# A change to a kernel

A Trainium2 kernel in raw Bass. Each change is traced through the code before it is run; then its result is given, and at the end why.

## The inputs

From the reference program:

~~~python
kernel_name = 'mk_flamingo_gated_d1_seqx_r8_c1d5ba'
~~~

The reference program's inputs, by name, type and shape:

~~~text
x: float32 [16, 128, 128]
ctx_768: float32 [16, 77, 96]
g_xattn: float32 [1]
g_ffn: float32 [1]
L0_xattn_Wq: float32 [128, 128]
L0_xattn_bq: float32 [128]
L0_xattn_Wkv: float32 [256, 96]
L0_xattn_bkv: float32 [256]
L0_xattn_Wo: float32 [128, 128]
L0_xattn_bo: float32 [128]
L0_ffn_Wg: float32 [4, 128, 4]
L0_ffn_bg: float32 [4, 4]
L0_ffn_W1: float32 [4, 128, 512]
L0_ffn_b1: float32 [4, 512]
L0_ffn_W2: float32 [4, 512, 128]
L0_ffn_b2: float32 [4, 128]
~~~

## The kernel

This version passes the check below. Parts that the changes do not touch are left out, as marked.

~~~python
from contextlib import ExitStack
import concourse.bass as bass
from concourse import mybir
P = 128
F32 = mybir.dt.float32
F32R = mybir.dt.float32r
BF16 = mybir.dt.bfloat16
ALU = mybir.AluOpType
ACT = mybir.ActivationFunctionType
AX = mybir.AxisListType
EPS = 1e-5
def flamingo_gated_block(
    nc: bass.Bass,
    x: bass.AP,
    ctx_in: bass.AP,
    g_xattn: bass.AP,
    g_ffn: bass.AP,
    Wq: bass.AP,
    bq: bass.AP,
    Wkv: bass.AP,
    bkv: bass.AP,
    Wo: bass.AP,
# ... lines 23 to 30 left out
):
    B, L, D = x.shape
    M, C = ctx_in.shape[1:]
    ROUNDS, _, E = Wg.shape
    F = W1.shape[2]
    H = 16
    DH = D // H
    SCALE = float(DH) ** -0.5
    HQ = 32 // DH
    NQ = P // 32
    N = B * L
    CH = 512
    NC = N // CH
    TC = CH // P
    NF = F // P
    STEPS = ROUNDS * NC
    HM = HQ * M
    PAIRS = STEPS // 2
    TP = 2 * TC
    UNITS = STEPS * E
    GATE_OPS = 11
    assert L == P and D == P and H == HQ * NQ and N % CH == 0 and F == NF * P and B % TC == 0 and NC == 4
    assert M <= P and C <= P and TC * M <= CH and F == CH and NF == 4 and STEPS == B
    KC = 3
    RP = -(-HM // KC)
# ... lines 56 to 65 left out
    PG = NQ * KC // 3
    with ExitStack() as stack:
        def sb(name, shape, dt=F32):
            return stack.enter_context(nc.sbuf_tensor(name, shape, dt))
        def sem(name):
            return stack.enter_context(nc.semaphore(name))
        ps = stack.enter_context(nc.psum_tensor("ps", [P, 8, CH], F32))
# ... lines 73 to 75 left out
        before = sb("before", [P, E, E])
        after = sb("after", [P, E, E])
# ... lines 78 to 80 left out
        NCOL = E * NF + E + 3
# ... lines 82 to 137 left out
        def early(name, shape, dt=F32):
            return attention.enter_context(nc.sbuf_tensor(name, shape, dt))
# ... lines 140 to 158 left out
        cw_d = nc.dram_tensor("cw_rows", (2, TP * E, P), F32).ap()
# ... lines 160 to 170 left out
        headmask_ready = sem("headmask_ready")
        tg_ready = sem("tg_ready")
        fill_done = sem("fill_done")
        v_ld = [sem(f"v_ld{c}") for c in range(NC)]
        bn_step = sem("bn_step")
        mv_ready = sem("mv_ready")
        veps_ready = sem("veps_ready")
        rstd_ready = sem("rstd_ready")
        xn_first = sem("xn_first")
        xn_ready = sem("xn_ready")
        bv_wide = sem("bv_wide")
        bo_gated = sem("bo_gated")
        xadd_done = sem("xadd_done")
        job_mm = sem("job_mm")
        job_act = sem("job_act")
        job_dve = sem("job_dve")
        q_hi_done = sem("q_hi_done")
        k_stage = sem("k_stage")
        w_hi = sem("w_hi")
        w_split = sem("w_split")
        scores_done = sem("scores_done")
        least_done = sem("least_done")
        exp_done = sem("exp_done")
        pv_done = sem("pv_done")
        den_done = sem("den_done")
        rden_done = sem("rden_done")
        rw_done = sem("rw_done")
        rT_done = sem("rT_done")
        rT_moved = sem("rT_moved")
        oT_ready = sem("oT_ready")
        wo_done = sem("wo_done")
        x1_done = sem("x1_done")
        wg_split = sem("wg_split")
        xt_done = sem("xt_done")
        cur_ready = sem("cur_ready")
        x_hi_done = sem("x_hi_done")
        x_split = sem("x_split")
        logits_done = sem("logits_done")
        gate_step = sem("gate_step")
        th_done = sem("th_done")
        wgt_done = sem("wgt_done")
        cw_ready = sem("cw_ready")
        cwT_done = sem("cwT_done")
        cwT_moved = sem("cwT_moved")
        cw_st = sem("cw_st")
        cwb_ld = [sem(f"cwb_ld{c}") for c in range(NC)]
        w1_done = sem("w1_done")
        gelu_done = sem("gelu_done")
        hi_done = sem("hi_done")
        lo_done = sem("lo_done")
        y_done = sem("y_done")
        y_read = sem("y_read")
        added = sem("added")
        fin_mm = sem("fin_mm")
        fin_done = sem("fin_done")
        SC = 0
        TB = 4
        YB = 4
        FIN = (6, 7, 6, 7)
        def acc(b):
            return ps[:, 6 + b % 2, :]
        jobs = {}
        last_on = {}
        readers = {"act": [], "dve": [], "router": [], "cwT": []}
        def job(key, reader, bank):
            jobs[key] = (len(jobs), reader, len(readers[reader]) + 1, bank, last_on.get(bank))
            readers[reader].append(key)
            last_on[bank] = key
        job("W", "act", 0)
        job("COLS", "act", 1)
        job(("CTX", 0), "act", 2)
        job(("K", 0), "act", 3)
        job(("V", 0), "act", 7)
        job(("XN", 0), "act", 4)
        job(("Q", 0), "dve", 5)
        job("BO", "dve", 6)
        XT_AT = (8, 12)
        def between(b):
            c, r = b // TC + 1, b % TC
            first, second = [], []
            if c < NC:
                first += [[(("CTX", c), "act")], [(("XN", c), "act")], [], []][r]
                second += [[(("K", c), "act")], [(("Q", c), "dve")], [(("V", c), "act")], []][r]
            if b in XT_AT:
                second.append((("XT", XT_AT.index(b)), "act"))
            if b == B - 2:
                second.append((("LG", 0), "router"))
            return first, second
        turn = [0]
        def next_job(key, reader):
            job(key, reader, TB + turn[0] % 2)
            turn[0] += 1
        for b in range(B):
            first, second = between(b)
            next_job(("PT", b, 0), "act")
            for key, reader in first:
                next_job(key, reader)
            next_job(("PT", b, 1), "act")
            next_job(("PT", b, 2), "act")
            for key, reader in second:
                next_job(key, reader)
        next_job(("CWT", 0), "cwT")
        next_job(("XT", 2), "act")
        def moved(eng, key):
            reader, n = jobs[key][1:3]
            if reader == "act":
                eng.wait_ge(job_act, n)
            elif reader == "dve":
                eng.wait_ge(job_dve, n)
            elif reader == "router":
                eng.wait_ge(gate_step, 2)
            else:
                eng.wait_ge(cwT_moved, 1)
        def written(eng, key):
            eng.wait_ge(job_mm, jobs[key][0] + 1)
        def bank(key):
            return ps[:, jobs[key][3], :]
        LN = [(0, 0), (0, 1), (0, 2), (0, 3), (1, 0), (1, 1), (1, 2), (1, 3)]
        POOL_LN = {4: (0, 2), 6: (0, 3), 7: (1, 0), 11: (1, 1), 15: (1, 2)}
        def LG(q):
            return bank(("LG", 0))[:, 0:TP * 2 * E] if q == 0 else ps[:, 6, 0:TP * 2 * E]
        def CWT(q):
            return bank(("CWT", 0))[0:TP * E, 0:P] if q == 0 else ps[0:TP * E, 7, 0:P]
        WP = E * F // 8
        W_AT = (2, 3, 5, 8, 9, 10, 12, 13)
        def router_at(u):
            q = u // (2 * E) + 1
            at = u % (2 * E)
            late = 1 if q == 1 else 0
            if q >= PAIRS:
                return q, False, False, False, False, False
            return (q, at == 1 + 2 * late, at == 2 + 2 * late, at == 3 + 2 * late, at == 3 + 2 * late,
                    at == 5 + late)
        x_v = x.rearrange("b l d -> l b d")
        out_v = out.rearrange("b l d -> l b d")
        kv_v = Wkv.rearrange("(h t d) c -> t h d c", h=H, t=2)
        bkv_v = bkv.rearrange("(h t d) -> t h d", h=H, t=2)
        block = stack.enter_context(nc.Block())
        @block.sync
        def _(sp):
            def load_x(c):
                sp.dma_start(x_sb[:, TC * c:TC * c + TC, :],
                             x_v[:, TC * c:TC * c + TC, :]).then_inc(x_in[c], 16)
            load_x(0)
            sp.dma_start(wq_in[:, :], Wq).then_inc(wproj_ld, 16)
            sp.dma_start(wk_in[:, :], kv_v[0].rearrange("h d c -> h d c")).then_inc(wproj_ld, 16)
            sp.dma_start(wv_in[:, :], kv_v[1].rearrange("h d c -> h d c")).then_inc(wproj_ld, 16)
            sp.dma_start(wo_in[:, :], Wo).then_inc(wproj_ld, 16)
            load_x(1)
            sp.dma_start(gates[:, 0:1], g_xattn.rearrange("(o a) -> o a", o=1).to_broadcast([P, 1])).then_inc(gates_ld, 16)
            sp.dma_start(gates[:, 1:2], g_ffn.rearrange("(o a) -> o a", o=1).to_broadcast([P, 1])).then_inc(gates_ld, 16)
            sp.dma_start(bo_in[:, :], bo.unsqueeze(0).to_broadcast([P, D])).then_inc(small_ld, 16)
            load_x(2)
            load_x(3)
            sp.dma_start(bg_row[:, :], bg.rearrange("r e -> (r e)").unsqueeze(0)
                          .to_broadcast([P, ROUNDS * E])).then_inc(moe_ld, 16)
            sp.dma_start(wg_in[:, :, :], Wg.rearrange("r h e -> h r e")).then_inc(moe_ld, 16)
            sp.dma_start(w1_in[:, :].rearrange("h (e f) -> h e f", e=E),
                         W1.rearrange("e h f -> h e f")).then_inc(moe_ld, 16)
            sp.dma_start(w2_in[:, :].rearrange("p (e k h) -> p e k h", e=E, k=NF),
                         W2.rearrange("e (k p) h -> p e k h", p=P)).then_inc(moe_ld, 16)
            def spread_weights(q):
                sp.wait_ge(cwT_moved, q + 1)
                if q >= 2:
                    sp.wait_ge(cwb_ld[2 * q % NC], 16 * (q // 2))
                    sp.wait_ge(cwb_ld[(2 * q + 1) % NC], 16 * (q // 2))
                sp.dma_start(cw_d[q % 2], cwT[:, :]).then_inc(cw_st, 16)
                sp.wait_ge(cw_st, 16 * (q + 1))
                for i in (2 * q, 2 * q + 1):
                    c = i % NC
                    if i >= NC:
                        sp.wait_ge(y_read, E * (i - NC) + E)
                    sp.dma_start(cwb[c].rearrange("p e n -> p (e n)"),
                                 cw_d[q % 2].rearrange("(i r) p -> i (r p)", i=2)[i % 2].unsqueeze(0)
                                 .to_broadcast([P, E * CH])).then_inc(cwb_ld[c], 16)
            def place_v(c):
                moved(sp, ("V", c))
                if c == 0:
                    sp.wait_ge(fill_done, 1)
                if c >= 2:
                    sp.wait_ge(pv_done, TC * (c - 1))
                for j, k, row, row_end, m, m_end in pieces:
                    sp.dma_start(v_st[row:row_end, c % 2, k, DH * j:DH * (j + 1), :],
                                 v_sb[m:m_end, c % 2, DH * j:DH * (j + 1), :]).then_inc(v_ld[c], 16)
            for c in range(NC):
                place_v(c)
            for q in range(PAIRS):
                spread_weights(q)
            for c in range(NC):
                sp.wait_ge(fin_done, c + 1)
                sp.dma_start(out_v[:, TC * c:TC * c + TC, :],
                             out_sb[:, TC * c:TC * c + TC, :]).then_inc(out_st, 16)
            sp.wait_ge(out_st, 16 * NC)
        @block.gpsimd
        def _(pool):
            nc.gpsimd.memset(ident[:, :], 0.0).then_inc(c_zero, 1)
            nc.gpsimd.memset(minus_half[:, :], -0.5).then_inc(c_zero, 1)
            nc.gpsimd.memset(head_at[:, :, :], 1.0).then_inc(c_zero, 1)
            nc.gpsimd.memset(before[:, :, :], 1.0).then_inc(c_zero, 1)
            nc.gpsimd.memset(after[:, :, :], 1.0).then_inc(c_zero, 1)
            pool.wait_ge(c_zero, 5)
# ... lines 372 to 384 left out
            def rstd_of(norm, c):
                n, tt = LN.index((norm, c)) + 1, slice(TC * c, TC * (c + 1))
                pool.wait_ge(mv_ready, TC * n)
                nc.gpsimd.tensor_scalar(veps[:, tt], mv[:, tt, 1], EPS, None, ALU.add).then_inc(veps_ready, 1)
                pool.wait_ge(veps_ready, n)
                nc.gpsimd.tensor_tensor(rstd[:, tt], veps[:, tt], minus_half[:, tt], ALU.pow).then_inc(rstd_ready, 1)
            def normalise(norm, c):
                pool.wait_ge(rstd_ready, LN.index((norm, c)) + 1)
                if norm == 1:
                    written(pool, ("XN", c))
                for b in range(TC * c, TC * (c + 1)):
                    nc.gpsimd.tensor_scalar(xn[:, b, :], x_sb[:, b, :], mv[:, b, 0:1], rstd[:, b:b + 1],
                                            ALU.subtract, ALU.mult).then_inc(xn_ready, 1)
# ... lines 398 to 412 left out
            def add_bias(b):
                if b == 0:
                    moved(pool, "BO")
                    pool.wait_ge(xn_first, TC)
                if b % TC == 0 and b > 0:
                    pool.wait_ge(xn_ready, TC * LN.index((0, b // TC)))
                nc.gpsimd.tensor_tensor(x_sb[:, b, :], x_sb[:, b, :], bo_row[:, :], ALU.add).then_inc(xadd_done, 1)
            def split_w(p):
                s = slice(p * WP, (p + 1) * WP)
                pool.wait_ge(w_hi, 2 * p + 2)
                nc.gpsimd.tensor_tensor(w1_lo[:, s], w1_in[:, s], w1_hi[:, s].bitcast(F32),
                                        ALU.subtract).then_inc(w_split, 1)
                nc.gpsimd.tensor_tensor(w2_lo[:, s], w2_in[:, s], w2_hi[:, s].bitcast(F32),
                                        ALU.subtract).then_inc(w_split, 1)
# ... lines 427 to 435 left out
            for b in range(B):
                if b + 2 < B:
                    stage_k(b + 2)
                if b in POOL_LN:
                    rstd_of(*POOL_LN[b])
                    normalise(*POOL_LN[b])
                add_bias(b)
                if b in W_AT:
                    split_w(W_AT.index(b))
            rstd_of(1, NC - 1)
            normalise(1, NC - 1)
        @block.scalar
        def _(act):
# ... lines 449 to 464 left out
            def move_ctx(c):
                written(act, ("CTX", c))
                nc.scalar.activation(ctxT[:, TC * c:TC * (c + 1), :].rearrange("p b m -> p (b m)"),
                                     bank(("CTX", c))[0:C, 0:TC * M], ACT.Copy).then_inc(job_act, 1)
            def move_v(c):
                written(act, ("V", c))
                if c >= 2:
                    act.wait_ge(v_ld[c - 2], 16 * len(pieces))
                nc.scalar.activation(v_sb[:, c % 2, :, :],
                                     bank(("V", c))[0:M, :].rearrange("m (b w) -> m w b", w=HQ * DH),
                                     ACT.Copy).then_inc(job_act, 1)
            def move_k(c):
                written(act, ("K", c))
                if c == 0:
                    moved(act, "COLS")
                nc.scalar.activation(kT[:, TC * M * c:TC * M * (c + 1)], bank(("K", c))[:, 0:TC * M],
                                     ACT.Identity, bias=bk_c[:, 0:1]).then_inc(job_act, 1)
            def move_xn(c):
                written(act, ("XN", c))
                if c >= 2:
                    written(act, ("Q", c - 2))
                nc.scalar.activation(xnT[:, c % 2, :], bank(("XN", c)), ACT.Copy).then_inc(job_act, 1)
            def stage_q(c):
                written(act, ("Q", c))
                if c >= 2:
                    act.wait_ge(scores_done, 2 * TC * (c - 1))
                nc.scalar.activation(q_hi[:, c % 2, :], bank(("Q", c)), ACT.Identity,
                                     bias=bq_s[:, 0:1]).then_inc(q_hi_done, 1)
            def exponentials(b, half):
                act.wait_ge(least_done, 2 * b + half + 1)
                if b >= 2 and half == 0:
                    written(act, ("PT", b - 2, 2))
                    act.wait_ge(den_done, b - 1)
                for h in range(2 * HQ * half, 2 * HQ * (half + 1)):
                    q, j = h // HQ, h % HQ
                    t = nc.scalar.activation(prob[:, b % 2, h * M:(h + 1) * M], ps[:, SC + q, j * M:(j + 1) * M],
                                             ACT.Exp, scale=-1.0, bias=least[:, b % 2, h:h + 1])
                t.then_inc(exp_done, 1)
            def move_pt(b, g):
                written(act, ("PT", b, g))
                if b >= 1:
                    act.wait_ge(pv_done, b)
                nc.scalar.activation(probT[0:RP, PG * g:PG * (g + 1), :],
                                     bank(("PT", b, g))[0:RP, :].rearrange("p (c l) -> p c l", l=L),
                                     ACT.Copy).then_inc(job_act, 1)
            def widen_rden(b):
                act.wait_ge(rden_done, b + 1)
                if b >= 2:
                    act.wait_ge(rT_done, b - 1)
                nc.scalar.activation(rden_w[:, b % 2, :].rearrange("p (h d) -> p h d", h=H),
                                     rden[:, :].unsqueeze(2).to_broadcast([P, H, DH]), ACT.Copy).then_inc(rw_done, 1)
            def move_rT(b):
                act.wait_ge(rT_done, b + 1)
                if b >= 2:
                    act.wait_ge(oT_ready, b - 1)
                nc.scalar.activation(rT_sb[:, b % 2, :], acc(b)[:, L:2 * L], ACT.Copy).then_inc(rT_moved, 1)
            def split_w(p):
                w = slice(p * WP, (p + 1) * WP)
                if p == 0:
                    act.wait_ge(moe_ld, 16 * 4)
                nc.scalar.activation(w1_hi[:, w], w1_in[:, w], ACT.Copy).then_inc(w_hi, 1)
                nc.scalar.activation(w2_hi[:, w], w2_in[:, w], ACT.Copy).then_inc(w_hi, 1)
            def move_cur(c):
                if c < NC - 1:
                    written(act, ("XT", c))
                    nc.scalar.activation(cur[:, CH * c:CH * (c + 1)], bank(("XT", c)), ACT.Copy).then_inc(job_act, 1)
                else:
                    act.wait_ge(xt_done, 1)
                    nc.scalar.activation(cur[:, CH * c:CH * (c + 1)], ps[:, 7, :], ACT.Copy).then_inc(cur_ready, 1)
            def gate(q):
                act.wait_ge(gate_step, GATE_OPS * (q + 1))
                nc.scalar.activation(th[:, :, :], half_d[:, :, :], ACT.Tanh).then_inc(th_done, 1)
            def move_cwT(q):
                if q == 0:
                    written(act, ("CWT", 0))
                else:
                    act.wait_ge(cwT_done, q)
                    act.wait_ge(cw_st, 16 * q)
                nc.scalar.activation(cwT[:, :], CWT(q), ACT.Copy).then_inc(cwT_moved, 1)
            move_ctx(0)
            move_k(0)
            move_v(0)
            move_xn(0)
            stage_q(0)
            act.wait_ge(gates_ld, 32)
            nc.scalar.activation(tgates[:, :], gates[:, :], ACT.Tanh).then_inc(tg_ready, 1)
            act.wait_ge(c_ready, 1)
            nc.scalar.activation(bv_w[:, :], ident[:, :], ACT.Identity, scale=0.0, bias=bv_c[:, 0:1]).then_inc(bv_wide, 1)
            exponentials(0, 0)
            exponentials(0, 1)
            for b in range(B):
                c, r = b // TC + 1, b % TC
                if b >= 1:
                    widen_rden(b - 1)
                if b + 1 < B:
                    exponentials(b + 1, 0)
                move_pt(b, 0)
                if c < NC:
                    if r == 0:
                        move_ctx(c)
                    if r == 1:
                        move_xn(c)
                if b + 1 < B:
                    exponentials(b + 1, 1)
                move_pt(b, 1)
                move_pt(b, 2)
                if b >= 1:
                    move_rT(b - 1)
                if c < NC:
                    if r == 0:
                        move_k(c)
                    if r == 1:
                        stage_q(c)
                    if r == 2:
                        move_v(c)
                if b in XT_AT:
                    move_cur(XT_AT.index(b))
                if b in W_AT:
                    split_w(W_AT.index(b))
                if b == 15:
                    gate(0)
            widen_rden(B - 1)
            move_cwT(0)
            def gelu(u, k):
                act.wait_ge(w1_done, NF * u + k + 1)
                if u >= 1:
                    act.wait_ge(lo_done, NF * (u - 1) + k + 1)
                e = u % E
                nc.scalar.activation(g_sb[:, k, :], ps[:, k, :], ACT.Gelu_apprx_tanh,
                                     bias=b1_c[:, e * NF + k:e * NF + k + 1]).then_inc(gelu_done, 1)
            def high(u, k):
                act.wait_ge(gelu_done, NF * u + k + 1)
                if u >= 2:
                    act.wait_ge(y_done, u - 1)
                nc.scalar.activation(h_hi[:, u % 2, k, :], g_sb[:, k, :], ACT.Copy).then_inc(hi_done, 1)
            def hidden(u):
                gelu(u, 0)
                gelu(u, 1)
                high(u, 0)
                gelu(u, 2)
                high(u, 1)
                gelu(u, 3)
                high(u, 2)
                high(u, 3)
            gelu(0, 0)
            move_rT(B - 1)
            gelu(0, 1)
            high(0, 0)
            gelu(0, 2)
            high(0, 1)
            gelu(0, 3)
            high(0, 2)
            high(0, 3)
            move_cur(2)
            for u in range(UNITS):
                if u + 1 < UNITS:
                    hidden(u + 1)
                if u == 3:
                    move_cur(NC - 1)
                q, _, _, at_gate, _, at_move = router_at(u)
                if at_gate:
                    gate(q)
                if at_move:
                    move_cwT(q)
        @block.vector
        def _(dve):
            nc.vector.memset(v_st[:, :, :, :, :], 0.0).then_inc(fill_done, 1)
            def moments(norm, c):
                if norm == 0:
                    dve.wait_ge(x_in[c], 16)
                else:
                    dve.wait_ge(x1_done, TC * (c + 1))
                for b in range(TC * c, TC * (c + 1)):
                    nc.vector.bn_stats(stats[:, b, :], x_sb[:, b, :]).then_inc(bn_step, 1)
                dve.wait_ge(bn_step, TC * (LN.index((norm, c)) + 1))
                for b in range(TC * c, TC * (c + 1)):
                    nc.vector.bn_aggr(mv[:, b, :], stats[:, b, :]).then_inc(mv_ready, 1)
            def low_q(c):
                dve.wait_ge(q_hi_done, c + 1)
                nc.vector.scalar_tensor_tensor(out=q_lo[:, c % 2, :], in0=bank(("Q", c)), scalar=bq_s[:, 0:1],
                                               in1=q_hi[:, c % 2, :].bitcast(F32),
                                               op0=ALU.add, op1=ALU.subtract).then_inc(job_dve, 1)
            def smallest(b, half):
                two = slice(2 * half, 2 * half + 2)
                scores = ps[:, SC + 2 * half:SC + 2 * half + 2, 0:HM].rearrange("p q (h m) -> p q h m", m=M)
                dve.wait_ge(scores_done, 2 * b + half + 1)
                if b >= 2:
                    dve.wait_ge(exp_done, 2 * b - 2)
                nc.vector.tensor_reduce(least[:, b % 2, :].rearrange("p (q h) -> p q h", q=NQ)[:, two, :], scores, AX.X,
                                        ALU.min).then_inc(least_done, 1)
            def denominators(b):
                dve.wait_ge(exp_done, 2 * b + 2)
                nc.vector.tensor_reduce(den[:, :], prob[:, b % 2, :].rearrange("p (h m) -> p h m", m=M), AX.X,
                                        ALU.add).then_inc(den_done, 1)
                dve.wait_ge(den_done, b + 1)
                if b >= 1:
                    dve.wait_ge(rw_done, b)
                nc.vector.reciprocal(rden[:, :], den[:, :]).then_inc(rden_done, 1)
            def normalise_o(b):
                dve.wait_ge(rT_moved, b + 1)
                if b >= 2:
                    dve.wait_ge(wo_done, b - 1)
                nc.vector.tensor_tensor(oT_sb[:, b % 2, :], acc(b)[:, 0:L], rT_sb[:, b % 2, :], ALU.mult).then_inc(oT_ready, 1)
            def add_residual(b):
                dve.wait_ge(wo_done, b + 1)
                dve.wait_ge(xadd_done, b + 1)
                nc.vector.scalar_tensor_tensor(out=x1_sb[:, b, :], in0=acc(b)[:, 2 * L:2 * L + D],
                                               scalar=tgates[:, 0:1], in1=x_sb[:, b, :],
                                               op0=ALU.mult, op1=ALU.add).then_inc(x1_done, 1)
            def split_x(i):
                c = i % NC
                if i < NC - 1:
                    moved(dve, ("XT", c))
                elif i == NC - 1:
                    dve.wait_ge(cur_ready, 1)
                else:
                    dve.wait_ge(added, E * (i - NC) + E)
                    dve.wait_ge(w1_done, E * NF * (i - NC + 1))
                cc = cur[:, c * CH:(c + 1) * CH]
                nc.vector.tensor_copy(x_hi[:, c, :], cc).then_inc(x_hi_done, 1)
                dve.wait_ge(x_hi_done, i + 1)
                nc.vector.tensor_tensor(x_lo[:, c, :], cc, x_hi[:, c, :].bitcast(F32),
                                        ALU.subtract).then_inc(x_split, 1)
            def low(u, k):
                dve.wait_ge(hi_done, NF * u + k + 1)
                if u >= 2:
                    dve.wait_ge(y_done, u - 1)
                nc.vector.tensor_tensor(h_lo[:, u % 2, k, :], g_sb[:, k, :],
                                        h_hi[:, u % 2, k, :].bitcast(F32), ALU.subtract).then_inc(lo_done, 1)
            def share(u):
                e, i = u % E, u // E
                dve.wait_ge(y_done, u + 1)
                dve.wait_ge(cwb_ld[i % NC], 16 * (i // NC + 1))
                if u >= 2:
                    dve.wait_ge(added, u - 1)
                nc.vector.scalar_tensor_tensor(out=contrib[:, u % 2, :], in0=ps[:, YB + u % 2, :],
                                               scalar=b2_c[:, e:e + 1], in1=cwb[i % NC][:, e, :],
                                               op0=ALU.add, op1=ALU.mult).then_inc(y_read, 1)
            def add_share(u):
                c = u // E % NC
                cc = cur[:, c * CH:(c + 1) * CH]
                dve.wait_ge(y_read, u + 1)
                if u >= 1:
                    dve.wait_ge(added, u)
                nc.vector.tensor_tensor(cc, cc, contrib[:, u % 2, :], ALU.add).then_inc(added, 1)
            def router(q):
                t = [GATE_OPS * q]
                def step(ins):
                    t[0] = t[0] + 1
                    ins.then_inc(gate_step, 1)
                def settle():
                    dve.wait_ge(gate_step, t[0])
                r = 2 * q // NC
                bgr = bg_row[:, r * E:(r + 1) * E].unsqueeze(1).to_broadcast([P, TP, E])
                lg_v = LG(q).rearrange("p (t n) -> p t n", t=TP)
                if q == 0:
                    written(dve, ("LG", 0))
                    dve.wait_ge(moe_ld, 16 * 4)
                else:
                    dve.wait_ge(logits_done, q)
                step(nc.vector.tensor_tensor(lga[:, :, :], lg_v[:, :, 0:E], bgr, ALU.add))
                settle()
                step(nc.vector.tensor_tensor(lg[:, :, :], lg_v[:, :, E:2 * E], lga[:, :, :], ALU.add))
                settle()
                other = lg[:, :, :].unsqueeze(2).to_broadcast([P, TP, E, E])
                mine = lg[:, :, :].unsqueeze(3).to_broadcast([P, TP, E, E])
                step(nc.vector.tensor_tensor(beat_ge[:, :, :, :], other, mine, ALU.is_ge))
                step(nc.vector.tensor_tensor(beat_gt[:, :, :, :], other, mine, ALU.is_gt))
                settle()
                step(nc.vector.tensor_tensor(beat_ge[:, :, :, :], beat_ge[:, :, :, :],
                                             before[:, :, :].unsqueeze(1).to_broadcast([P, TP, E, E]), ALU.mult))
                step(nc.vector.tensor_tensor(beat_gt[:, :, :, :], beat_gt[:, :, :, :],
                                             after[:, :, :].unsqueeze(1).to_broadcast([P, TP, E, E]), ALU.mult))
                settle()
                step(nc.vector.tensor_tensor(beat_ge[:, :, :, :], beat_ge[:, :, :, :], beat_gt[:, :, :, :], ALU.add))
                settle()
                step(nc.vector.tensor_reduce(rank[:, :, :], beat_ge[:, :, :, :], AX.X, ALU.add))
                settle()
                step(nc.vector.scalar_tensor_tensor(out=sel_lg[:, :, :], in0=rank[:, :, :], scalar=2.0,
                                                    in1=lg[:, :, :], op0=ALU.is_lt, op1=ALU.mult))
                settle()
                step(nc.vector.tensor_reduce(sel_sum[:, :], sel_lg[:, :, :], AX.X, ALU.add))
                settle()
                step(nc.vector.scalar_tensor_tensor(out=half_d[:, :, :],
                                                    in0=sel_sum[:, :].unsqueeze(2).to_broadcast([P, TP, E]),
                                                    scalar=-0.5, in1=lg[:, :, :], op0=ALU.mult, op1=ALU.add))
            def weights(q):
                dve.wait_ge(th_done, q + 1)
                nc.vector.tensor_scalar(wgt[:, :, :], th[:, :, :], 0.5, 0.5, ALU.mult,
                                        ALU.add).then_inc(wgt_done, 1)
                dve.wait_ge(wgt_done, q + 1)
                if q == 1:
                    written(dve, ("CWT", 0))
                if q >= 2:
                    dve.wait_ge(cwT_done, q - 1)
                for i in range(2):
                    t = nc.vector.scalar_tensor_tensor(
                        out=cw[:, i, :, :].rearrange("p e t -> p t e"), in0=rank[:, TC * i:TC * i + TC, :], scalar=2.0,
                        in1=wgt[:, TC * i:TC * i + TC, :], op0=ALU.is_lt, op1=ALU.mult)
                t.then_inc(cw_ready, 1)
            def finish(c):
                dve.wait_ge(fin_mm, c + 1)
                nc.vector.scalar_tensor_tensor(
                    out=out_sb[:, TC * c:TC * (c + 1), :], in0=ps[:, FIN[c], :].rearrange("p (b d) -> p b d", b=TC),
                    scalar=tgates[:, 1:2], in1=x1_sb[:, TC * c:TC * (c + 1), :],
                    op0=ALU.mult, op1=ALU.add).then_inc(fin_done, 1)
            moments(0, 0)
            dve.wait_ge(c_ready, 2)
            nc.vector.tensor_reduce(head_mask[:, :], head_at[:, :, :].rearrange("p q h -> p h q"), AX.X,
                                    ALU.add).then_inc(headmask_ready, 1)
            dve.wait_ge(rstd_ready, 1)
            for b in range(TC):
                nc.vector.tensor_scalar(xn[:, b, :], x_sb[:, b, :], mv[:, b, 0:1], rstd[:, b:b + 1],
                                        ALU.subtract, ALU.mult).then_inc(xn_first, 1)
            moments(0, 1)
            moved(dve, "COLS")
            low_q(0)
            smallest(0, 0)
            smallest(0, 1)
            written(dve, "BO")
            dve.wait_ge(bo_gated, 1)
            nc.vector.scalar_tensor_tensor(out=bo_row[:, :], in0=bank("BO")[:, 0:D], scalar=tgates[:, 0:1],
                                           in1=bo_in[:, :], op0=ALU.mult, op1=ALU.add).then_inc(job_dve, 1)
            dve.wait_ge(c_ready, 4)
            for b in range(B):
                c, r = b // TC + 1, b % TC
                if b + 1 < B:
                    smallest(b + 1, 0)
                if c < NC:
                    if r == 2:
                        low_q(c)
                denominators(b)
                if b + 1 < B:
                    smallest(b + 1, 1)
                if b >= 2:
                    add_residual(b - 2)
                if b >= 1:
                    normalise_o(b - 1)
                if r == 2 and 1 <= c < NC - 1:
                    moments(0, c + 1)
                if r == 2 and c >= 2:
                    moments(1, c - 2)
                if b == 9:
                    split_x(0)
                if b == 13:
                    split_x(1)
                if b == 14:
                    router(0)
                if b == 15:
                    weights(0)
                if b == 3:
                    dve.wait_ge(moe_ld, 16 * 4)
                    nc.vector.tensor_copy(wg_s[:, :, 0, :], wg_in[:, :, :]).then_inc(wg_split, 1)
                    dve.wait_ge(wg_split, 1)
                    nc.vector.tensor_tensor(wg_s[:, :, 1, :], wg_in[:, :, :], wg_s[:, :, 0, :].bitcast(F32),
                                            ALU.subtract).then_inc(wg_split, 1)
            add_residual(B - 2)
            low(0, 0)
            normalise_o(B - 1)
            low(0, 1)
            low(0, 2)
            low(0, 3)
            split_x(NC - 2)
            for u in range(UNITS):
                i = u // E
                q, _, at_router, _, at_weights, _ = router_at(u)
                if u + 1 < UNITS:
                    low(u + 1, 0)
                if u >= 1:
                    add_share(u - 1)
                if u == 0:
                    add_residual(B - 1)
                    moments(1, NC - 1)
                if u + 1 < UNITS:
                    low(u + 1, 1)
                if u % E == 0 and E <= u < UNITS - (NC - 1) * E:
                    split_x(i - 1 + NC)
                if u + 1 < UNITS:
                    low(u + 1, 2)
                    low(u + 1, 3)
                if u == 3:
                    split_x(NC - 1)
                if at_router:
                    router(q)
                if at_weights:
                    weights(q)
                share(u)
                if u % E == 1 and i > STEPS - NC:
                    finish(i - 1 - (STEPS - NC))
            add_share(UNITS - 1)
            finish(NC - 1)
        @block.tensor
        def _(pe):
            mm = nc.tensor.matmul
            tr = nc.tensor.transpose
            def claim(key):
                held = jobs[key][4]
                if held is not None:
                    moved(pe, held)
            pe.wait_ge(c_ready, 1)
            pe.wait_ge(wproj_ld, 16 * 4)
            tr(bank("W")[:, 0:P], wq_in[:, :], ident[:, :])
            tr(bank("W")[0:C, P:2 * P], wk_in[:, :], ident[:, :])
            tr(bank("W")[0:C, 2 * P:3 * P], wv_in[:, :], ident[:, :])
            tr(bank("W")[:, 3 * P:4 * P], wo_in[:, :], ident[:, :]).then_inc(job_mm, 1)
            pe.wait_ge(rows_ld, 16 * 5)
            tr(bank("COLS")[:, 0:NCOL], rows_in[:, :], ident[0:NCOL, 0:NCOL]).then_inc(job_mm, 1)
            def transpose_ctx(c):
                key = ("CTX", c)
                claim(key)
                pe.wait_ge(ctx_ld[c], 16)
                for t in range(TC):
                    m = tr(bank(key)[0:C, t * M:(t + 1) * M], ctx_sb[:, TC * c + t, :], ident[0:M, 0:M])
                m.then_inc(job_mm, 1)
            def project_k(c):
                key = ("K", c)
                claim(key)
                moved(pe, ("CTX", c))
                mm(bank(key)[:, 0:TC * M].rearrange("p (b m) -> p b m", b=TC), wT[0:C, 1, :],
                   ctxT[:, TC * c:TC * (c + 1), :], start=True, stop=True).then_inc(job_mm, 1)
            def transpose_xn(c):
                key = ("XN", c)
                claim(key)
                if c == 0:
                    pe.wait_ge(xn_first, TC)
                else:
                    pe.wait_ge(xn_ready, TC * LN.index((0, c)))
                for t in range(TC):
                    m = tr(bank(key)[:, t * L:(t + 1) * L], xn[:, TC * c + t, :], ident[:, :])
                m.then_inc(job_mm, 1)
            def project_q(c):
                key = ("Q", c)
                claim(key)
                moved(pe, ("XN", c))
                mm(bank(key), wT[:, 0, :], xnT[:, c % 2, :], start=True, stop=True).then_inc(job_mm, 1)
            def project_v(c):
                key = ("V", c)
                claim(key)
                moved(pe, ("CTX", c))
                for t in range(TC):
                    m = mm(bank(key)[0:M, t * D:(t + 1) * D], ctxT[:, TC * c + t, :], wT[0:C, 2, :], start=True, stop=True)
                m.then_inc(job_mm, 1)
# ... lines 907 to 920 left out
            def transpose_probs(b, g):
                key = ("PT", b, g)
                claim(key)
                pe.wait_ge(exp_done, 2 * b + (1 if g == 0 else 2))
                for k in range(PG):
                    q, c = (PG * g + k) // KC, (PG * g + k) % KC
                    n, at = rows_of[c], q * HM + RP * c
                    t = tr(bank(key)[0:n, k * L:(k + 1) * L], prob[:, b % 2, at:at + n], ident[:, :])
                t.then_inc(job_mm, 1)
            def weigh_values(b):
                c = b // TC
                moved(pe, ("PT", b, 2))
                pe.wait_ge(v_ld[c], 16 * len(pieces))
                if b == 0:
                    moved(pe, "BO")
                if b >= 2:
                    pe.wait_ge(x1_done, b - 1)
                for k in range(KC):
                    n = rows_of[k]
                    for q in range(NQ):
                        t = mm(acc(b)[32 * q:32 * q + 32, 0:L], v_st[0:n, c % 2, k, :, b % TC * NQ + q],
                           probT[0:n, KC * q + k, :], start=k == 0, stop=k == KC - 1)
                t.then_inc(pv_done, 1)
            def transpose_rden(b):
                pe.wait_ge(rw_done, b + 1)
                tr(acc(b)[:, L:2 * L], rden_w[:, b % 2, :], ident[:, :]).then_inc(rT_done, 1)
            def project_o(b):
                pe.wait_ge(oT_ready, b + 1)
                mm(acc(b)[:, 2 * L:2 * L + D], oT_sb[:, b % 2, :], wT[:, 3, :], start=True, stop=True).then_inc(wo_done, 1)
            def transpose_x(c):
                if c < NC - 1:
                    claim(("XT", c))
                    into = bank(("XT", c))
                else:
                    into = ps[:, 7, :]
                pe.wait_ge(xn_ready, TC * LN.index((1, c)))
                for t in range(TC):
                    m = tr(into[:, t * L:(t + 1) * L], xn[:, TC * c + t, :], ident[:, :])
                m.then_inc(job_mm if c < NC - 1 else xt_done, 1)
            def logits(q):
                if q == 0:
                    claim(("LG", 0))
                    pe.wait_ge(wg_split, 2)
                pe.wait_ge(x_split, 2 * q + 2)
                if q >= 1:
                    pe.wait_ge(gate_step, GATE_OPS * q)
                r = 2 * q // NC
                wg = wg_s[:, r, :, :].rearrange("p s e -> p (s e)")
                for t in range(TP):
                    o = LG(q)[:, t * 2 * E:(t + 1) * 2 * E]
                    c, at = 2 * q % NC + t // TC, slice(t % TC * P, t % TC * P + P)
                    mm(o, x_hi[:, c, at], wg, start=True, stop=False)
                    m = mm(o, x_lo[:, c, at], wg, start=False, stop=True)
                m.then_inc(job_mm if q == 0 else logits_done, 1)
            def transpose_weights(q):
                if q == 0:
                    claim(("CWT", 0))
                pe.wait_ge(cw_ready, q + 1)
                if q >= 1:
                    pe.wait_ge(cwT_moved, q)
                tr(CWT(q), cw[:, :, :, :].rearrange("p i e t -> p (i e t)"),
                   ident[:, :]).then_inc(job_mm if q == 0 else cwT_done, 1)
            def up(u):
                e, i = u % E, u // E
                c = i % NC
                pe.wait_ge(x_split, i + 1)
                for k in range(NF):
                    w = slice(e * F + k * P, e * F + (k + 1) * P)
                    if u >= 1:
                        pe.wait_ge(gelu_done, NF * (u - 1) + k + 1)
                    mm(ps[:, k, :], w1_hi[:, w], x_hi[:, c, :], start=True, stop=False)
                    mm(ps[:, k, :], w1_hi[:, w], x_lo[:, c, :], start=False, stop=False)
                    mm(ps[:, k, :], w1_lo[:, w], x_hi[:, c, :], start=False, stop=True).then_inc(w1_done, 1)
            def down(u):
                e = u % E
                if u >= 2:
                    pe.wait_ge(y_read, u - 1)
                yb = ps[:, YB + u % 2, :]
                for k in range(NF):
                    w = slice((e * NF + k) * D, (e * NF + k + 1) * D)
                    pe.wait_ge(lo_done, NF * u + k + 1)
                    hh, hl = h_hi[:, u % 2, k, :], h_lo[:, u % 2, k, :]
                    mm(yb, w2_hi[:, w], hh, start=k == 0, stop=False)
                    mm(yb, w2_hi[:, w], hl, start=False, stop=False)
                    m = mm(yb, w2_lo[:, w], hh, start=False, stop=k == NF - 1)
                m.then_inc(y_done, 1)
            def transpose_cur(c):
                pe.wait_ge(added, E * (STEPS - NC + c) + E)
                if c >= 2:
                    pe.wait_ge(fin_done, c - 1)
                for t in range(TC):
                    b = c * TC + t
                    m = tr(ps[:, FIN[c], t * P:(t + 1) * P], cur[:, b * P:(b + 1) * P], ident[:, :])
                m.then_inc(fin_mm, 1)
            transpose_ctx(0)
            moved(pe, "W")
            project_k(0)
            project_v(0)
            transpose_xn(0)
            project_q(0)
            pe.wait_ge(bv_wide, 1)
            mm(bank("BO")[:, 0:D], bv_w[:, :], wT[:, 3, :], start=True, stop=True).then_inc(job_mm, 1)
            moved(pe, "COLS")
            scores(0, 0)
            scores(0, 1)
            for b in range(B):
                c, r = b // TC + 1, b % TC
                if b + 1 < B:
                    scores(b + 1, 0)
                if b >= 1:
                    weigh_values(b - 1)
                transpose_probs(b, 0)
                if c < NC:
                    if r == 0:
                        transpose_ctx(c)
                    if r == 1:
                        transpose_xn(c)
                if b + 1 < B:
                    scores(b + 1, 1)
                if b >= 1:
                    transpose_rden(b - 1)
                transpose_probs(b, 1)
                transpose_probs(b, 2)
                if b >= 2:
                    project_o(b - 2)
                if c < NC:
                    if r == 0:
                        project_k(c)
                    if r == 1:
                        project_q(c)
                    if r == 2:
                        project_v(c)
                if b in XT_AT:
                    transpose_x(XT_AT.index(b))
                if b == B - 2:
                    logits(0)
            weigh_values(B - 1)
            transpose_rden(B - 1)
            project_o(B - 2)
            transpose_weights(0)
            transpose_x(2)
            pe.wait_ge(w_split, 16)
            pe.wait_ge(exp_done, 2 * B)
            up(0)
            for u in range(UNITS):
                i = u // E
                q, at_logits, _, _, _, at_transpose = router_at(u)
                if u + 1 < UNITS:
                    up(u + 1)
                if u == 0:
                    project_o(B - 1)
                    moved(pe, ("XT", 2))
                    pe.wait_ge(cwT_moved, 1)
                if u == 3:
                    pe.wait_ge(x1_done, B)
                    transpose_x(NC - 1)
                if at_logits:
                    logits(q)
                if at_transpose:
                    transpose_weights(q)
                if u % E == 1 and i > STEPS - NC:
                    transpose_cur(i - 1 - (STEPS - NC))
                down(u)
            transpose_cur(NC - 1)
_INS = ["x", "ctx_768", "g_xattn", "g_ffn", "L0_xattn_Wq", "L0_xattn_bq", "L0_xattn_Wkv", "L0_xattn_bkv",
        "L0_xattn_Wo", "L0_xattn_bo", "L0_ffn_Wg", "L0_ffn_bg", "L0_ffn_W1", "L0_ffn_b1", "L0_ffn_W2", "L0_ffn_b2"]
def kernel(**inputs):
    import numpy as _np
    import concourse.bacc as _bacc
    from concourse import mybir as _mybir
    from concourse.bass_utils import run_bass_kernel_spmd as _run
    nc = _bacc.Bacc("TRN2", target_bir_lowering=False, num_devices=1)
    arrays, args = {}, []
    for name in _INS:
        a = _np.ascontiguousarray(inputs[name])
        arrays[f"in_{name}_dram"] = a
        args.append(nc.dram_tensor(f"in_{name}_dram", a.shape, _mybir.dt.from_np(a.dtype), kind="ExternalInput").ap())
    x = inputs["x"]
    args.append(nc.dram_tensor("out_0_dram", x.shape, _mybir.dt.float32, kind="ExternalOutput").ap())
    flamingo_gated_block(nc, *args)
    r = _run(nc, [arrays], core_ids=[0])
    return r.results[0]["out_0_dram"]
~~~

## The check

Each version is built for the chip and then run in the instruction-level simulator with its race detector on. The run must end, and the outputs must be finite and agree with the reference within bounds. A version can fail by a data race, a semaphore race, a deadlock, NaN or inf, wrong values, a read of memory that it has not written, or a refusal by the build. The simulator fills memory that was never written with NaN and refuses most reads of bytes that still belong to an earlier tile.

## Change 1, to the kernel above

~~~diff
--- before.py
+++ after.py
@@ -244,7 +244,7 @@
         job(("XN", 0), "act", 4)
         job(("Q", 0), "dve", 5)
         job("BO", "dve", 6)
-        XT_AT = (8, 12)
+        XT_AT = (10, 12)
         def between(b):
             c, r = b // TC + 1, b % TC
             first, second = [], []
@@ -253,7 +253,7 @@
                 second += [[(("K", c), "act")], [(("Q", c), "dve")], [(("V", c), "act")], []][r]
             if b in XT_AT:
                 second.append((("XT", XT_AT.index(b)), "act"))
-            if b == B - 2:
+            if b == B - 1:
                 second.append((("LG", 0), "router"))
             return first, second
         turn = [0]
@@ -286,13 +286,15 @@
         def bank(key):
             return ps[:, jobs[key][3], :]
         LN = [(0, 0), (0, 1), (0, 2), (0, 3), (1, 0), (1, 1), (1, 2), (1, 3)]
-        POOL_LN = {4: (0, 2), 6: (0, 3), 7: (1, 0), 11: (1, 1), 15: (1, 2)}
+        POOL_LN = {4: (0, 2), 7: (0, 3), 9: (1, 0), 11: (1, 1), 15: (1, 2)}
+        MOMENTS = {1: (0, 2), 5: (0, 3), 7: (1, 0), 10: (1, 1), 14: (1, 2)}
+        SPLIT_X = {11: 0, 13: 1}
         def LG(q):
             return bank(("LG", 0))[:, 0:TP * 2 * E] if q == 0 else ps[:, 6, 0:TP * 2 * E]
         def CWT(q):
             return bank(("CWT", 0))[0:TP * E, 0:P] if q == 0 else ps[0:TP * E, 7, 0:P]
         WP = E * F // 8
-        W_AT = (2, 3, 5, 8, 9, 10, 12, 13)
+        W_AT = (2, 3, 5, 6, 8, 10, 12, 13)
         def router_at(u):
             q = u // (2 * E) + 1
             at = u % (2 * E)
@@ -581,10 +583,8 @@
                     move_cur(XT_AT.index(b))
                 if b in W_AT:
                     split_w(W_AT.index(b))
-                if b == 15:
-                    gate(0)
             widen_rden(B - 1)
-            move_cwT(0)
+            gate(0)
             def gelu(u, k):
                 act.wait_ge(w1_done, NF * u + k + 1)
                 if u >= 1:
@@ -613,6 +613,7 @@
             gelu(0, 2)
             high(0, 1)
             gelu(0, 3)
+            move_cwT(0)
             high(0, 2)
             high(0, 3)
             move_cur(2)
@@ -788,38 +789,33 @@
             dve.wait_ge(c_ready, 4)
             for b in range(B):
                 c, r = b // TC + 1, b % TC
+                if b >= 3:
+                    add_residual(b - 3)
                 if b + 1 < B:
                     smallest(b + 1, 0)
-                if c < NC:
-                    if r == 2:
-                        low_q(c)
+                if b >= 2:
+                    normalise_o(b - 2)
+                if c < NC and r == 2:
+                    low_q(c)
                 denominators(b)
                 if b + 1 < B:
                     smallest(b + 1, 1)
-                if b >= 2:
-                    add_residual(b - 2)
-                if b >= 1:
-                    normalise_o(b - 1)
-                if r == 2 and 1 <= c < NC - 1:
-                    moments(0, c + 1)
-                if r == 2 and c >= 2:
-                    moments(1, c - 2)
-                if b == 9:
-                    split_x(0)
-                if b == 13:
-                    split_x(1)
-                if b == 14:
-                    router(0)
-                if b == 15:
-                    weights(0)
+                if b in MOMENTS:
+                    moments(*MOMENTS[b])
+                if b in SPLIT_X:
+                    split_x(SPLIT_X[b])
                 if b == 3:
                     dve.wait_ge(moe_ld, 16 * 4)
                     nc.vector.tensor_copy(wg_s[:, :, 0, :], wg_in[:, :, :]).then_inc(wg_split, 1)
                     dve.wait_ge(wg_split, 1)
                     nc.vector.tensor_tensor(wg_s[:, :, 1, :], wg_in[:, :, :], wg_s[:, :, 0, :].bitcast(F32),
                                             ALU.subtract).then_inc(wg_split, 1)
+            add_residual(B - 3)
+            normalise_o(B - 2)
+            router(0)
+            weights(0)
+            low(0, 0)
             add_residual(B - 2)
-            low(0, 0)
             normalise_o(B - 1)
             low(0, 1)
             low(0, 2)
@@ -1052,16 +1048,16 @@
                         project_v(c)
                 if b in XT_AT:
                     transpose_x(XT_AT.index(b))
-                if b == B - 2:
+                if b == B - 1:
                     logits(0)
             weigh_values(B - 1)
             transpose_rden(B - 1)
             project_o(B - 2)
-            transpose_weights(0)
-            transpose_x(2)
             pe.wait_ge(w_split, 16)
             pe.wait_ge(exp_done, 2 * B)
             up(0)
+            transpose_weights(0)
+            transpose_x(2)
             for u in range(UNITS):
                 i = u // E
                 q, at_logits, _, _, _, at_transpose = router_at(u)
~~~

### Trace

1. The hunks in order.
 - `XT_AT` becomes (10, 12): job table, banks 4/5, `cur`.
 - Job `("LG", 0)` moves from b = 14 to b = 15.
 - `POOL_LN`, `MOMENTS`, `SPLIT_X` and `W_AT` change: `mv_ready`, `xn_ready`, `x_split`, `w_hi`, `w_split`.
 - ACT: `gate(0)` goes after `widen_rden(B - 1)`; `move_cwT(0)` goes after `gelu(0, 3)`.
 - DVE loop: `add_residual(b - 3)` comes first, `normalise_o(b - 2)` follows `smallest(b + 1, 0)`; the tail holds `add_residual(13)`, `normalise_o(14)`, `router(0)`, `weights(0)`, `low(0, 0)`, `add_residual(14)`, `normalise_o(15)`.
 - PE: `logits(0)` at b = 15; `up(0)` before `transpose_weights(0)` and `transpose_x(2)`.

2. Job order. `written` uses a position in `jobs`, so PE must issue in table order. At b = 10 (c = 3, r = 2) the table has PT0, PT1, PT2, V3, XT0. PE issues exactly that, with `project_v(3)` before `transpose_x(0)`; ACT does `move_v(3)` and then `move_cur(0)`. At b = 15 the table has PT0, PT1, PT2, LG, then CWT, XT2. PE issues `logits(0)`, then (`up(0)` being no job) `transpose_weights(0)` and `transpose_x(2)`. XT2 stays ACT's last job. The tables agree.

3. Banks 4/5. The turn alternates, so LG shares a bank with PT(15,1), CWT with PT(15,2), and XT2 with LG. `claim(("LG", 0))` waits for PT(15,1) to be moved. XT2 waits `gate_step` 2; both reads of LG are router steps 1 and 2. `down(0)` follows `moved(pe, ("XT", 2))` and `cwT_moved` 1, so ACT has finished with both banks. The Trainium skill's PSUM page makes two engines on one bank and quadrant at once an error; each of these handovers has a wait.

4. Layer-norm counts. `MOMENTS` gives (0,2), (0,3), (1,0), (1,1), (1,2) at b = 1, 5, 7, 10, 14, in `LN` order after (0,0) and (0,1).
 - b = 7 needs `x1_done` 4; residuals 0..4 have been issued.
 - b = 10 needs 8; `add_residual(7)` opens that trip.
 - b = 14 needs 12; `add_residual(11)` opens it.
 The last two are exact fits, and both waits follow their producer on the same queue. (1,3) at u = 0 follows `add_residual(15)`.

5. Pool side. Pool 4 waits `mv_ready` 12 (DVE 1), pool 7 waits 16 (DVE 5), pool 9 waits 20 (DVE 7), pool 11 waits 24 (DVE 10), pool 15 waits 28 (DVE 14). PE's XN(2) at b = 5 needs `xn_ready` 8, given at pool 4; XN(3) at b = 9 needs 12, given at pool 7. XT0 at PE 10 needs 16 from pool 9; XT1 at PE 12 needs 20 from pool 11. `add_bias(12)` needs 12, already given. Can a blocked pool starve scores? `stage_k(b + 2)` precedes the norm wait: pool 11 issues `stage_k(13)` before waiting on DVE 10, and DVE 10 needs only scores up to 11. The bodies of `scores` and `stage_k` are left out; their calls stay in place.

6. Overwrites around the norms. Does `moments(1, c)` overwrite `mv` while pool still reads it? It waits `x1_done`, which follows `xadd_done`, which follows `add_bias`, which follows the `xn_ready` (or `xn_first`) of that chunk. `normalise(1, c)` overwrites `xn` only after `written(pool, ("XN", c))`. Both hold at the new trips.

7. Weight splitting. `W_AT` has eight entries, used by ACT and pool alike. Pool 6 waits `w_hi` 8 from ACT 6, pool 12 waits 14 from ACT 12. ACT 12 first runs `move_cur(1)`, which needs pool 11, already past. Total `w_split` is 16, what PE waits for. No cycle there.

8. DVE loop, middle trip b = 8. `add_residual(5)` needs `wo_done` 6, from `project_o(5)` at PE 7, which needs `oT_ready` 6 from `normalise_o(5)` at DVE 7. `smallest(9, 0)` needs the scores opening PE 8. `normalise_o(6)` needs `rT_moved` 7, from ACT 7, fed by `transpose_rden(6)` at PE 7. PE 8's `weigh_values(7)` needs `x1_done` 6, the first DVE instruction of this trip. PE 8's `project_o(6)` needs `oT_ready` 7, given before `denominators(8)`. `denominators(8)` needs `exp_done` 18 from ACT 7 and `rw_done` 8 from the start of ACT 8. Every arrow points to an earlier trip or an earlier place in this one.

9. First trips. DVE 2: `normalise_o(0)`; PE 2: `project_o(0)`; DVE 3: `add_residual(0)`; PE 3: `weigh_values(2)` needs `x1_done` 1. For `low_q(c)` at r = 2: Q was staged at ACT r = 1, and PT(b,1) claiming Q's bank waits `job_dve`. What precedes `low_q` is `normalise_o(b - 2)`, which needs ACT b - 1 only. No loop closes.

10. Reuse of `acc` banks 6/7. For one b: pv, rT, `move_rT`, `normalise_o`, `project_o`, `add_residual`, then `weigh_values(b + 2)` on `x1_done` b + 1. `rT_sb` is guarded by `oT_ready` b - 1, `oT_sb` by `wo_done` b - 1. Each is a semaphore, so the later DVE positions keep the order.

11. `split_x(0)` at DVE 11 needs XT0 from ACT 10; `split_x(1)` at DVE 13 needs XT1 from ACT 12. `logits(0)` at PE 15 needs `x_split` 2, met by then.

12. Tail. PE 15's `project_o(13)` needs `normalise_o(13)` from DVE 15. `logits(0)` follows. DVE then takes `add_residual(13)` (`wo_done` 14), `normalise_o(14)` (`rT_moved` 15 from ACT 15) and `router(0)`. PE: `weigh_values(15)` needs `x1_done` 14; `transpose_rden(15)` needs `rw_done` 16, issued before `gate(0)`; `project_o(14)` needs `oT_ready` 15. `up(0)` needs `w_split` 16, `exp_done` 32, `x_split` 1. None of these waits on `weights(0)`.

13. Is there a cycle through `low(0, 0)` before `add_residual(14)`? `low(0, 0)` needs `hi_done` 1: ACT `gate(0)`, `gelu(0, 0)`, `move_rT(15)`, `gelu(0, 1)`, `high(0, 0)`. Those need `gate_step` 11, `w1_done` 2, `rT_done` 16 and `oT_ready` 14, all free of `low(0, 0)`. ACT's `move_cwT(0)` needs `transpose_weights(0)`, whose `cw_ready` comes from `weights(0)`, issued before `low(0, 0)`. `move_cur(2)` needs XT2: `xn_ready` 24 wants pool 15 only. `split_x(2)` comes after all lows. No cycle.

14. Adjacent router and weights on DVE. The Trainium skill's VectorE page warns that a same-engine read after write is not safe without a semaphore. `rank` is settled by `settle()`; `th` waits `th_done` 1, which itself waits `gate_step` 11; `wgt` waits `wgt_done`. The q ≥ 1 buffers `half_d` and `th` are touched again only after `weights(0)`.

15. What `up(0)` loses by moving: the earlier `cw_ready` and `xn_ready` 24 waits. Banks 0-3 are covered by `exp_done` 32, since each `exponentials` follows its `smallest`. SBUF that the later phase may share with `early` buffers is in left-out lines. ACT's first `gelu` still follows `gate(0)`, so it follows `router(0)` and `denominators(15)`; PE's `probT` and `rden_w` reads precede `up(0)`. No printed line shows an exposed reuse.

16. Later use of bank 6: `logits(1)` waits `x_split` 4, which follows `add_residual(14)` on DVE. Bank 7: `x1_done` B guards XT3. Residuals run 0..12, 13, 14, 15 and normalise_o runs 0..13, 14, 15: none skipped or repeated.

17. Weighing. No new operand shape or allocation appears. The riskiest new access is `up(0)` into banks 0-3 ahead of the router tail, closed by `pe.wait_ge(exp_done, 2 * B)`; the tightest count is `moments(1, 2)` at b = 14, closed by `add_residual(b - 3)` opening that trip. The remaining doubt is the unseen overlay of early buffers. The forecast is a pass.

Verdict before the run: it passes the check (chance of passing: 90 in 100).

### Result

The version passed the check.

## Why change 1 passed

A near version deadlocked:

~~~text
DeadlockException: Deadlock detected!
simulate(): machine quiescent with 7 timeline(s) still parked — deadlock:
  Core 0: PE waits for DVE, DVE waits for PE.
  Core 0: PE is stuck at I-5438 (EventSemaphore, just before kernel.py:924): gate_step (Sem158) is 0 and must be >= 2. DVE I-2985 (TensorTensor, kernel.py:726) would add 1, but comes 5 instructions after I-2978, where DVE is stuck; 87 more instructions would add to it.
  Core 0: DVE is stuck at I-2978 (EventSemaphore, just before kernel.py:672): wo_done (Sem150) is 13 and must be >= 14. PE I-5450 (Matmult, kernel.py:945) would add 1, but comes 10 instructions after I-5438, where PE is stuck; 2 more instructions would add to it.
[cut]
~~~

From that version to this one:

~~~diff
--- before.py
+++ after.py
@@ -254,5 +254,5 @@
             if b in XT_AT:
                 second.append((("XT", XT_AT.index(b)), "act"))
-            if b == B - 2:
+            if b == B - 1:
                 second.append((("LG", 0), "router"))
             return first, second
@@ -790,22 +790,19 @@
             for b in range(B):
                 c, r = b // TC + 1, b % TC
+                if b >= 3:
+                    add_residual(b - 3)
                 if b + 1 < B:
                     smallest(b + 1, 0)
-                if c < NC:
-                    if r == 2:
-                        low_q(c)
+                if b >= 2:
+                    normalise_o(b - 2)
+                if c < NC and r == 2:
+                    low_q(c)
                 denominators(b)
                 if b + 1 < B:
                     smallest(b + 1, 1)
-                if b >= 2:
-                    add_residual(b - 2)
-                if b >= 1:
-                    normalise_o(b - 1)
                 if b in MOMENTS:
                     moments(*MOMENTS[b])
                 if b in SPLIT_X:
                     split_x(SPLIT_X[b])
-                if b == B - 1:
-                    router(0)
                 if b == 3:
                     dve.wait_ge(moe_ld, 16 * 4)
@@ -814,7 +811,10 @@
                     nc.vector.tensor_tensor(wg_s[:, :, 1, :], wg_in[:, :, :], wg_s[:, :, 0, :].bitcast(F32),
                                             ALU.subtract).then_inc(wg_split, 1)
+            add_residual(B - 3)
+            normalise_o(B - 2)
+            router(0)
             weights(0)
+            low(0, 0)
             add_residual(B - 2)
-            low(0, 0)
             normalise_o(B - 1)
             low(0, 1)
@@ -1049,5 +1049,5 @@
                 if b in XT_AT:
                     transpose_x(XT_AT.index(b))
-                if b == B - 2:
+                if b == B - 1:
                     logits(0)
             weigh_values(B - 1)
~~~

The place most easily broken is the PSUM bank that `("LG", 0)` holds until the router reads it. `claim` makes the next job on that bank wait for `gate_step` 2, which only `router(0)` supplies.

In the near version `job LG` and `logits(0)` sat at `B - 2`. The jobs alternate between two banks, so `("PT", 15, 1)` was the next claimant. PE therefore stood at "gate_step (Sem158) is 0 and must be >= 2" before `project_o(13)`. DVE stood in `add_residual(13)`, at "wo_done (Sem150) is 13 and must be >= 14", ahead of its `router(0)` at `b == B - 1`. The message gives both waits; that the claim is PT(15,1) follows from the code.

Here `if b == B - 1:` puts LG after the three PT jobs of trip 15. No PT claims it; the next claimant is `("XT", 2)`. PE issues `project_o(13)` before `logits(0)`, so `add_residual(13)` can complete. `weigh_values(15)` needs `add_residual(13)`, ACT's move of PT(15,2) and the last `v_ld`; `transpose_rden(15)` needs ACT's `widen_rden(15)`, and `project_o(14)` needs `normalise_o(14)`. None needs the router, and `transpose_x(2)` comes after them.

The starting kernel also had LG at `B - 2`, but its `router(0)` ran in DVE trip 14, before `add_residual(13)`. The deciding rule, in-order queues plus `claim`, comes from code and message.

The trace in hindsight. The forecast was right. Steps 2, 3 and 12 decided it together: job order, LG's bank passing to XT2, and `project_o(13)` ahead of `logits(0)`. No step spelled out that a PT of trip 15 must not claim LG, and step 17 ranked `up(0)` as riskiest instead.

Step 9 is false in "which needs ACT b - 1 only": `normalise_o(4)` at b = 6 also waits `wo_done` 3, and `smallest(b + 1, 0)`, also ahead of `low_q`, waits for that trip's scores. Both are met earlier, so the conclusion stands.

Steps 5 and 15 left doubts on left-out lines (`scores`, `stage_k`, early buffers). The pass settles these for the simulator; a chip run is not run.

To carry over. When a job or its reader moves in a kernel with rotating PSUM banks, find the next claimant of that bank and check that nothing the reader's queue waits for first is issued behind that claim.
